# A change to a kernel

A Trainium2 kernel in raw Bass for eight cores. Each change is traced through the code before it is run; then its result is given, and at the end why.

## The inputs

From the reference program:

~~~python
kernel_name = 'mk_seq_preln_d1_jaxref_1024_8058e7'
def setup_inputs(seed: int = 0):
    np.random.seed(seed)
    _w = jnp.asarray
    def _L0_attn_setup():
        import jax, jax.numpy as jnp
        import numpy as np
        import math
        HIDDEN = 1024
        HEADS = 16
        HEAD_DIM = HIDDEN // HEADS
        NUM_FEATURES = 64
        B, N = (4, 4096)
        def _feature_map(x, rf):
            proj = jnp.einsum('bhnd,fd->bhnf', x, rf) / jnp.sqrt(jnp.float32(NUM_FEATURES))
            norm = jnp.linalg.norm(x, axis=-1, keepdims=True)
            return jnp.exp(proj - norm)
        key = jax.random.key(seed)
        ks = jax.random.split(key, 5)
        x = jax.random.normal(ks[0], (B, N, HIDDEN), dtype=jnp.float32)
        w_qkv = jax.random.normal(ks[1], (3 * HIDDEN, HIDDEN), dtype=jnp.float32) / math.sqrt(HIDDEN)
        w_out = jax.random.normal(ks[2], (HIDDEN, HIDDEN), dtype=jnp.float32) / math.sqrt(HIDDEN)
        b_out = jnp.zeros((HIDDEN,), dtype=jnp.float32)
        random_features = jax.random.normal(ks[3], (NUM_FEATURES, HEAD_DIM), dtype=jnp.float32)
        return {'x': x, 'w_qkv': w_qkv, 'w_out': w_out, 'b_out': b_out, 'random_features': random_features}
    _L0_attn_in = _L0_attn_setup()
    def _L0_ffn_setup():
        import jax, jax.numpy as jnp
        import numpy as np
        HIDDEN = 1024
        INTER = 4096
        key = jax.random.key(seed)
        k1, k2, k3, k4, k5 = jax.random.split(key, 5)
        hidden_states = jax.random.normal(k1, (4, 2048, HIDDEN), dtype=jnp.float32)
        W1 = jax.random.normal(k2, (HIDDEN, INTER), dtype=jnp.float32) * (1.0 / np.sqrt(HIDDEN))
        b1 = jax.random.normal(k3, (INTER,), dtype=jnp.float32) * 0.02
        W2 = jax.random.normal(k4, (INTER, HIDDEN), dtype=jnp.float32) * (1.0 / np.sqrt(INTER))
        b2 = jax.random.normal(k5, (HIDDEN,), dtype=jnp.float32) * 0.02
        return {'hidden_states': hidden_states, 'W1': W1, 'b1': b1, 'W2': W2, 'b2': b2}
    _L0_ffn_in = _L0_ffn_setup()
    _d = {
        "L0_attn_x": _L0_attn_in["x"],
        "L0_attn_w_qkv": _L0_attn_in["w_qkv"],
        "L0_attn_w_out": _L0_attn_in["w_out"],
        "L0_attn_b_out": _L0_attn_in["b_out"],
        "L0_attn_random_features": _L0_attn_in["random_features"],
        "L0_ffn_W1": _L0_ffn_in["W1"],
        "L0_ffn_b1": _L0_ffn_in["b1"],
        "L0_ffn_W2": _L0_ffn_in["W2"],
        "L0_ffn_b2": _L0_ffn_in["b2"],
    }
    _x0 = _d["L0_attn_x"]
    _d["L0_attn_x"] = jax.random.normal(jax.random.fold_in(jax.random.key(seed), 1), (8, 2048, 1024), dtype=_x0.dtype)
    del _x0
    return _d
~~~

## The kernel

This version passes the check below. Parts that the changes do not touch are left out, as marked.

~~~python
import math
import numpy as np
from contextlib import ExitStack
import concourse.bass as bass
import concourse.mybir as mybir
from concourse.bass_utils import run_bass_kernel_spmd
F32 = mybir.dt.float32
BF16 = mybir.dt.bfloat16
AF = mybir.ActivationFunctionType
OP = mybir.AluOpType
NCORES = 8
D = 1024
T = 2048
INTER = 4096
C1 = 512
NC1 = T // C1
TH = 1024
NTH = T // TH
# ... lines 19 to 25 stand in the diff
DVE_SEMS = ("dve_init", "dve_zero", "dve_xsq", "dve_msq", "dve_var", "dve_sub", "dve_u", "dve_ksq",
            "dve_kpre", "dve_kvs", "dve_ssb", "dve_qsq", "dve_den", "dve_rec", "dve_qn", "dve_m",
            "dve_x2", "dve_l2q", "dve_l2m", "dve_l2v", "dve_l2s", "dve_u2", "dve_acc", "dve_o")
DMA_SEMS = ("d_bias", "d_x0a", "d_x0b", "d_x0c", "d_x0d", "d_wka", "d_wkb", "d_wkc", "d_wkd", "d_obk", "d_obq", "d_rf", "d_wva", "d_wvb", "d_x1", "d_x2",
            "d_x3", "d_expf", "d_wq", "d_wo", "d_xr0", "d_xr1", "d_xr2", "d_xr3", "d_w1a", "d_w1b",
            "d_w2a", "d_w2b", "d_o0", "d_o1", "d_o2")
def build_nc():
    nc = bass.Bass("TRN2", target_bir_lowering=False)
    xs = nc.dram_tensor("xs", [NC1 * 128, 8 * C1], F32, kind="ExternalInput").ap()
    wk = nc.dram_tensor("wk", [4 * 128, 2048], F32, kind="ExternalInput").ap()
    wv = nc.dram_tensor("wv", [2 * 128, 4096], F32, kind="ExternalInput").ap()
    wq = nc.dram_tensor("wq", [128, 8192], F32, kind="ExternalInput").ap()
# ... lines 38 to 47 stand in the diff
    outT = nc.dram_tensor("outT", [D, T], F32, kind="ExternalOutput").ap()
    def rows(ap, k):
        return ap[128 * k:128 * k + 128, :]
    outT_r = outT.rearrange("(j p) t -> p j t", p=128)
    with ExitStack() as es:
        S = {n: es.enter_context(nc.semaphore(n))
             for n in PE_SEMS + ACT_SEMS + DVE_SEMS + DMA_SEMS}
        def sbuf(n, sh, dt, stack=es):
            return stack.enter_context(nc.sbuf_tensor(n, sh, dt))
        cst = sbuf("cst", [128, 8], F32)
# ... lines 58 to 69 stand in the diff
        scols = sbuf("s_cols", [128, 256], BF16)
        first = sbuf("first", [128, 1], F32)
        nrmk = sbuf("nrmk", [128, 64], F32)
        nrmk2 = sbuf("nrmk2", [128, 64], F32)
        Mt = [sbuf(f"Mt{i}", [128, C1], BF16) for i in range(2)]
        Rt = [sbuf(f"Rt{i}", [128, C1], BF16) for i in range(2)]
        Vt = sbuf("Vt", [128, C1], F32)
# ... lines 77 to 81 left out
        rRb = [sbuf(f"rRb{i}", [128, C1], BF16) for i in range(2)]
        U = sbuf("u", [128, 8 * T], BF16)
        qt = sbuf("qt_sb", [128, 8 * T], BF16)
        wqb = sbuf("wq_bf", [128, 8 * D], BF16)
        h_sb = wqb
        q_c = sbuf("q_c", [128, 8 * C1], BF16)
        sqb = sbuf("sqb", [128, 8 * C1], BF16)
        xb2 = [sqb, q_c]
        with ExitStack() as ea:
            xst = [sbuf(f"xst{i}", [128, 8 * C1], BF16, ea) for i in range(2)]
            wkb = sbuf("wk_bf", [128, 8 * D], BF16, ea)
            wvb = sbuf("wv_bf", [128, 8 * D], BF16, ea)
            k_c = sbuf("k_c", [128, 8 * C1], BF16, ea)
            kpre = [sbuf(f"kpre{i}", [128, D], F32, ea) for i in range(2)]
        with ExitStack() as ea:
            sbuf("pad0", [128, 16 * C1], BF16, ea)
            wob = sbuf("woutT_bf", [128, 8 * D], BF16, ea)
        x2 = sbuf("x2_sb", [128, 8 * T], F32)
        with ExitStack() as ea:
            kp_c = sbuf("kp_c", [128, 4 * D], BF16, ea)
            v_c = sbuf("v_c", [128, 4 * D], BF16, ea)
        with ExitStack() as ea:
            Mb = sbuf("M_bf", [128, 8 * D], BF16, ea)
        ostg = [sbuf(f"ostg{i}", [128, TH], F32) for i in range(3)]
        PA = es.enter_context(nc.psum_tensor("PA", [128, 1024], F32))
        PB = es.enter_context(nc.psum_tensor("PB", [128, 1024], F32))
        PC = es.enter_context(nc.psum_tensor("PC", [128, 1024], F32))
        PD = es.enter_context(nc.psum_tensor("PD", [128, 1024], F32))
        def half(ps, k):
            return ps[:, 512 * k:512 * k + 512]
        A0, A1 = half(PA, 0), half(PA, 1)
        B0, B1 = half(PB, 0), half(PB, 1)
        K0, K1 = half(PC, 0), half(PC, 1)
        D0, D1 = half(PD, 0), half(PD, 1)
# ... lines 116 to 121 stand in the diff
        W2g = [qt[:, 8192:12288], qt[:, 12288:16384]]
        def cols8(ap):
            return ap.rearrange("p (j t) -> p j t", j=8)
        def piece(buf, c, k, n=1):
            return buf[:, c * 4096 + k * C1:c * 4096 + (k + n) * C1]
        def blk(buf, k, n=1):
# ... lines 128 to 133 stand in the diff
        def pe_prog(t):
            def mm(out, lhsT, rhs, k, n):
                return t.matmul(out, lhsT, rhs, start=k == 0, stop=k == n - 1)
            def warm(n):
                for _ in range(n):
                    t.matmul(B0, ones[:], piece(U, 3, 0), start=True, stop=True)
            def ln1_first():
                t.wait_ge(S["dve_init"], N_INIT)
                warm(14)
                for q in range(5):
                    if q < 4:
                        t.wait_ge(S["d_x0" + "abcd"[q]], 16)
                        for dc in (2 * q, 2 * q + 1):
                            i = mm(D0, ones[:], blk(xst[0], dc), dc, 8)
                        if q == 3:
                            i.then_inc(S["pe_sum"], 1)
                    if q > 0:
                        t.wait_ge(S["dve_xsq"], q)
                        for dc in (2 * q - 2, 2 * q - 1):
                            i = mm(D1, ones[:], piece(U, 0, dc), dc, 8)
                i.then_inc(S["pe_ssq"], 1)
                warm(14)
            def ln1_sum(c):
# ... lines 157 to 159 left out
                for dc in range(8):
                    i = mm(D0, ones[:], blk(xst[c % 2], dc), dc, 8)
                i.then_inc(S["pe_sum"], 1)
            def ln1_ssq(c):
# ... lines 164 to 167 left out
                for dc in range(8):
                    i = mm(D1, ones[:], piece(U, c, dc), dc, 8)
                i.then_inc(S["pe_ssq"], 1)
            def key_group(c, j):
# ... lines 172 to 176 left out
                for dc in range(8):
                    if j == 0:
                        if c == 0:
                            t.wait_ge(S["dve_u"], dc + 1)
                        elif dc % 4 == 0:
                            t.wait_ge(S["dve_u"], u_done(c) - 1 + dc // 4)
                    i = mm(BIG[j % 2], wkb[:, j // 2 * 2048 + dc * 256 + j % 2 * 128:
                                               j // 2 * 2048 + dc * 256 + j % 2 * 128 + 128],
                           piece(U, c, dc), dc, 8)
                i.then_inc(S["pe_k"], 1)
            def value_group(c, k):
# ... lines 188 to 191 left out
                elif n == 4:
# ... lines 193 to 195 left out
                elif c > 0:
                    t.wait_ge(S["dve_kvs"], c)
                for dc in range(8):
                    i = mm(EXP[k % 2],
# ... lines 200 to 202 left out
            def key_norms(c):
# ... lines 204 to 209 left out
                for s4 in range(4):
                    for j in range(8):
                        i = mm(D0[:, s4 * 16:(s4 + 1) * 16],
                               sqb[:, j * C1 + s4 * 128:j * C1 + (s4 + 1) * 128],
                               obkb[:, 16 * j:16 * (j + 1)], j, 8)
                i.then_inc(S["pe_nk"], 1)
            def key_features(c, s4):
                n = 4 * c + s4
                if n == 0:
                    t.wait_ge(S["d_rf"], 16)
                else:
                    t.wait_ge(S["dve_kpre"], n)
# ... lines 222 to 228 stand in the diff
                t.wait_ge(S["act_v"], 8 * c + 8)
                for p in range(8):
                    for s4 in range(4):
                        i = mm(PB[:, p * 128:(p + 1) * 128],
                               v_c[:, s4 * D + p * 128:s4 * D + (p + 1) * 128],
                               kp_c[:, s4 * D + p * 128:s4 * D + (p + 1) * 128], s4, 4)
# ... lines 235 to 238 left out
                for p in range(8):
                    for s4 in range(4):
                        i = mm(D1[:, p:p + 1], kp_c[:, s4 * D + p * 128:s4 * D + (p + 1) * 128],
                               onec[:, 0:1], s4, 4)
                i.then_inc(S["pe_ks"], 1)
            def query_group(c, j):
# ... lines 245 to 247 left out
                if n >= 2:
                    t.wait_ge(S["act_q"], n - 1)
                else:
                    t.wait_ge(S["act_k"], 31 + n)
                for dc in range(8):
                    i = mm(BIG[j % 2], wqb[:, dc * D + j * 128:dc * D + (j + 1) * 128],
                           piece(U, c, dc), dc, 8)
                i.then_inc(S["pe_q"], 1)
            def query_norms(c):
                t.wait_ge(S["dve_qsq"], 8 * c + 8)
                t.wait_ge(S["act_nk"], NC1)
                if c > 0:
                    t.wait_ge(S["act_e1"], c)
                else:
# ... lines 262 to 287 stand in the diff
                    t.wait_ge(S["act_sc"], 4)
                    t.wait_ge(S["dve_ssb"], NC1)
                else:
                    t.wait_ge(S["dve_den"], c)
                t.wait_ge(S["act_qt"], 8 * c + 8)
                for p in range(8):
                    a, g = divmod(p, 4)
# ... lines 295 to 310 stand in the diff
            def out_group(c, j):
                n = 8 * c + j
                if n == 0:
                    t.wait_ge(S["dve_m"], 8)
                if j == 0:
                    t.wait_ge(S["dve_qn"], 8 * c + 8)
                if n < 2:
                    t.wait_ge(S["act_q"], 31 + n)
                elif n < 10:
# ... lines 320 to 325 stand in the diff
                    i = mm(out_bank(c, j), Mb[:, p * D + j * 128:p * D + (j + 1) * 128],
                           piece(qt, c, p), p, 8)
                i.then_inc(S["pe_out"], 1)
            def ln2_sum(i):
                t.wait_ge(S["act_xb"], 8 * i + 8)
                if i == 0:
# ... lines 332 to 334 left out
                for j in range(8):
                    m = mm(D0, ones[:], blk(xb2[i % 2], j), j, 8)
                m.then_inc(S["pe_l2s"], 1)
            def ln2_ssq(i):
# ... lines 339 to 343 left out
                for j in range(8):
                    m = mm(D1, ones[:], piece(U, i, j), j, 8)
                m.then_inc(S["pe_l2q"], 1)
            def ffn_up(gp, th, gg):
                n0 = 16 * gp + 8 * th + 4 * gg
                if th == 0:
                    t.wait_ge(S["d_w1a" if gg == 0 else "d_w1b"], 16 * (gp + 1))
                if gp == 0 and gg == 0:
                    t.wait_ge(S["dve_u2"], 4 * th + 4)
                for ic in range(4):
                    n = n0 + ic
                    if n == 0:
                        t.wait_ge(S["dve_qn"], 32)
                    elif n == 1:
# ... lines 358 to 360 left out
                    ps = PB if ic % 2 == 0 else PA
                    for dc in range(8):
                        for r in range(2):
                            m = mm(half(ps, r),
                                   W1g[gg][:, dc * 512 + ic * 128:dc * 512 + (ic + 1) * 128],
                                   piece(U, 2 * th + r, dc), dc, 8)
                    m.then_inc(S["pe_f1"], 1)
            def ffn_down(gp, th):
                b0 = 16 * gp + 8 * th
                if th == 0:
                    t.wait_ge(S["d_w2a"], 16 * (gp + 1))
                    t.wait_ge(S["d_w2b"], 16 * (gp + 1))
                for j in range(8):
                    n = b0 + j
                    ps = PC if j % 2 == 0 else PD
                    if n == 0:
                        t.wait_ge(S["dve_x2"], 32)
                    elif n == 1:
                        t.wait_ge(S["act_l2m"], NC1)
                        t.wait_ge(S["dve_l2v"], NC1)
                    elif n - 1 <= 48:
# ... lines 382 to 387 stand in the diff
                        for r in range(2):
                            m = mm(half(ps, r),
                                   W2g[icg // 4][:, (icg % 4) * 1024 + j * 128:
                                                 (icg % 4) * 1024 + (j + 1) * 128],
                                   h_sb[:, icg * 1024 + r * 512:icg * 1024 + (r + 1) * 512], icg, 8)
                    m.then_inc(S["pe_f2"], 1)
            ln1_first()
            for c in range(NC1):
                for j in range(8):
# ... lines 397 to 399 left out
                    if 0 < c < NC1 - 1:
                        if j == 3:
                            ln1_sum(c + 1)
                        elif j == 5:
                            ln1_ssq(c + 1)
                for k in range(8):
                    value_group(c, k)
                    if k == 1:
                        key_norms(c)
                    if k % 2 == 1:
                        key_features(c, k // 2)
                    if c == 0 and k == 2:
                        ln1_sum(1)
# ... lines 413 to 419 stand in the diff
                    else:
                        out_group(s - 4, j)
                    if s == 0 and j == 1:
                        key_value(NC1 - 1)
                    if j == 0:
                        if 2 <= s <= 5:
                            denom(s - 2)
                        if 1 <= s <= 4:
                            query_norms(s - 1)
                    if s == 0 and j >= 5:
# ... lines 430 to 438 stand in the diff
                    if s >= 5:
                        if j == 1:
                            ln2_sum(s - 5)
                        elif j == 3:
                            ln2_ssq(s - 5)
            for gp in range(NG // 2):
                for th in range(NTH):
                    ffn_up(gp, th, 0)
                    if gp == 0 and th == 0:
                        ln2_sum(3)
                        ln2_ssq(3)
                    ffn_up(gp, th, 1)
                    ffn_down(gp, th)
        def act_prog(s):
            def mean(c):
                s.wait_ge(S["pe_sum"], c + 1)
                s.mul(Mt[c % 2][:], D0, cst[:, 0:1]).then_inc(S["act_mean"], 1)
# ... lines 456 to 464 left out
            def key_copy(c, j):
# ... lines 466 to 469 left out
                s.copy(out=blk(k_c, j), in_=BIG[j % 2]).then_inc(S["act_k"], 1)
            def value_copy(c, k):
# ... lines 472 to 475 left out
                s.copy(out=v_c[:, s4 * D + r * 512:s4 * D + (r + 1) * 512],
                       in_=EXP[k % 2]).then_inc(S["act_v"], 1)
            def key_norms(c):
                s.wait_ge(S["pe_nk"], c + 1)
                s.activation(out=nrmk[:], in_=D0[:, 0:64], func=AF.Ln).then_inc(S["act_nk"], 1)
# ... lines 481 to 485 left out
            def key_exp(c, s4):
# ... lines 487 to 489 left out
                s.activation(out=kp_c[:, s4 * D:(s4 + 1) * D], in_=kpre[s4 % 2][:],
                             func=AF.Exp).then_inc(S["act_kp"], 1)
            def query_copy(c, j):
                s.wait_ge(S["pe_q"], 8 * c + j + 1)
                if c > 0:
                    s.wait_ge(S["pe_qp"], 8 * (c - 1) + j + 1)
                    if j == 0:
                        s.wait_ge(S["dve_qsq"], 8 * c)
                s.copy(out=blk(q_c, j), in_=BIG[j % 2]).then_inc(S["act_q"], 1)
            def query_exp(c, p):
                s.wait_ge(S["pe_qp"], 8 * c + p + 1)
                s.activation(out=piece(qt, c, p), in_=PROJ[p % 2], func=AF.Exp,
                             scale=cst[:, 2:3]).then_inc(S["act_qt"], 1)
            def query_norm(c, step):
                if step == 0:
                    s.wait_ge(S["pe_nq"], c + 1)
                    s.activation(out=nq[:], in_=D0, func=AF.Ln).then_inc(S["act_e1"], 1)
                elif step == 1:
# ... lines 508 to 516 left out
            def recip_copy(c):
                s.wait_ge(S["dve_rec"], 2 * c + 2)
                if c >= 2:
                    s.wait_ge(S["pe_ex"], 8 * (c - 1))
                s.copy(out=rRb[c % 2][:], in_=rR[:]).then_inc(S["act_rr"], 1)
            def x2_copy(c, j):
                s.wait_ge(S["dve_x2"], 8 * c + j + 1)
                if j == 0:
                    if c == 0:
                        s.wait_ge(S["pe_nq"], NC1)
                    elif c == 1:
                        s.wait_ge(S["pe_qp"], 32)
                        s.wait_ge(S["dve_qsq"], 32)
                    else:
                        s.wait_ge(S["dve_u2"], 2 * (c - 2) + 2)
                        s.wait_ge(S["pe_l2s"], c - 1)
                s.copy(out=blk(xb2[c % 2], j), in_=piece(x2, c, j)).then_inc(S["act_xb"], 1)
            def ln2_mean(i):
                s.wait_ge(S["pe_l2s"], i + 1)
                if i >= 2:
                    s.wait_ge(S["dve_l2s"], 2 * (i - 2) + 2)
                s.mul(Mt[i % 2][:], D0, cst[:, 0:1]).then_inc(S["act_l2m"], 1)
# ... lines 539 to 550 left out
            s.activation(out=msq[:], in_=D0, func=AF.Square,
                         scale=cst[:, 0:1]).then_inc(S["act_m0"], 1)
            rstd(0)
            for c in range(NC1):
# ... lines 555 to 570 left out
                    rstd(1)
                key_exp(c, 1)
                value_copy(c, 5)
                value_copy(c, 6)
                key_exp(c, 2)
                value_copy(c, 7)
# ... lines 577 to 597 stand in the diff
                                           [64, 4, 8])).then_inc(S["act_sc"], 1)
                    if 1 <= sl <= 4 and 2 <= j <= 4:
                        query_norm(sl - 1, j - 2)
                    if 2 <= sl <= 5 and j == 3:
                        recip_copy(sl - 2)
                    if sl >= 4 and j >= 1:
                        x2_copy(sl - 4, j - 1)
                    if sl >= 5:
                        if j == 2:
                            ln2_mean(sl - 5)
                        elif j == 5:
                            ln2_rstd(sl - 5)
                if sl >= 4:
                    x2_copy(sl - 4, 7)
            s.wait_ge(S["d_bias"], 48)
            for n in range(64):
# ... lines 614 to 616 left out
                gp, k = divmod(n, 16)
                ps = PB if n % 2 == 0 else PA
                s.wait_ge(S["pe_f1"], n + 1)
                if n >= 8 and n % 8 == 0:
                    s.wait_ge(S["pe_f2"], n)
                g = 2 * gp + (k % 8) // 4
                s.activation(out=h_sb[:, (n % 8) * 1024:(n % 8 + 1) * 1024], in_=ps[:],
                             func=AF.Relu,
                             bias=b1s[:, g * 4 + n % 4:g * 4 + n % 4 + 1]).then_inc(S["act_h"], 1)
        def dve_prog(v):
            def init(ap, val):
                v.memset(ap, val).then_inc(S["dve_init"], 1)
            def x_square(c):
                v.wait_ge(S[f"d_x{c}"], 16)
                for h in range(2):
                    a = blk(xst[c % 2], 4 * h, 4)
                    v.tensor_mul(piece(U, c, 4 * h, 4), a, a).then_inc(S["dve_xsq"], 1)
# ... lines 634 to 637 left out
            def variance(c):
# ... lines 639 to 643 left out
                v.scalar_tensor_tensor(out=Vt[:], in0=D1, scalar=cst[:, 0:1], in1=msq[:],
                                       op0=OP.mult, op1=OP.subtract).then_inc(S["dve_var"], 1)
            def center(c):
                for h in range(2):
                    a = cols8(blk(xst[c % 2], 0, 8))[:, 4 * h:4 * h + 4]
                    v.tensor_sub(a, a, Mt[c % 2][:, None, :].broadcast_to(
                        [128, 4, C1])).then_inc(S["dve_sub"], 1)
            def scale(c):
                v.wait_ge(S["act_rstd"], c + 1)
                for h in range(2):
                    v.wait_ge(S["dve_sub"], u_done(c) - 1 + h)
                    v.tensor_mul(cols8(piece(U, c, 0, 8))[:, 4 * h:4 * h + 4],
                                 cols8(blk(xst[c % 2], 0, 8))[:, 4 * h:4 * h + 4],
                                 Rt[c % 2][:, None, :].broadcast_to(
                                     [128, 4, C1])).then_inc(S["dve_u"], 1)
            def key_square(c, j):
# ... lines 660 to 662 left out
                v.tensor_mul(blk(sqb, j), blk(k_c, j), blk(k_c, j)).then_inc(S["dve_ksq"], 1)
            def key_exponent(c, s4):
# ... lines 665 to 668 left out
                v.scalar_tensor_tensor(
# ... lines 670 to 674 left out
                    op0=OP.mult, op1=OP.subtract).then_inc(S["dve_kpre"], 1)
            def kv_add(c):
                v.wait_ge(S["pe_kv"], c + 1)
                if c == 0:
                    v.tensor_copy(out=kvs[:], in_=PB[:]).then_inc(S["dve_kvs"], 1)
                else:
                    v.wait_ge(S["dve_kvs"], c)
                    v.tensor_add(kvs[:], kvs[:], PB[:]).then_inc(S["dve_kvs"], 1)
                v.wait_ge(S["pe_ks"], c + 1)
                if c == 0:
                    v.tensor_copy(out=ssb[:], in_=D1[:, 0:8]).then_inc(S["dve_ssb"], 1)
                else:
                    v.wait_ge(S["dve_ssb"], c)
                    v.tensor_add(ssb[:], ssb[:], D1[:, 0:8]).then_inc(S["dve_ssb"], 1)
            def query_square(c, j):
                v.wait_ge(S["act_q"], 8 * c + j + 1)
                if j == 0:
                    if c == 0:
                        v.wait_ge(S["pe_nk"], NC1)
                    else:
                        v.wait_ge(S["pe_nq"], c)
# ... lines 696 to 702 stand in the diff
                if c > 0:
                    v.wait_ge(S["dve_rec"], 2 * c)
                v.tensor_add(rD[:], D1, rE[c % 2][:]).then_inc(S["dve_den"], 1)
            def recip(c, h):
                hs = slice(256 * h, 256 * h + 256)
                v.wait_ge(S["dve_den"], c + 1)
# ... lines 709 to 717 stand in the diff
                    v.wait_ge(S[f"d_xr{c}"], 16)
                v.scalar_tensor_tensor(out=piece(x2, c, j), in0=out_bank(c, j),
                                       scalar=bout[:, j:j + 1], in1=piece(x2, c, j),
                                       op0=OP.add, op1=OP.add).then_inc(S["dve_x2"], 1)
            def ln2_square(i, h):
                v.wait_ge(S["act_xb"], 8 * i + 4 * h + 4)
                a = blk(xb2[i % 2], 4 * h, 4)
                v.tensor_mul(piece(U, i, 4 * h, 4), a, a).then_inc(S["dve_l2q"], 1)
# ... lines 726 to 730 left out
            def ln2_variance(i):
                v.wait_ge(S["pe_l2q"], i + 1)
                v.wait_ge(S["dve_l2m"], i + 1)
                v.scalar_tensor_tensor(out=Vt[:], in0=D1, scalar=cst[:, 0:1], in1=msq[:],
                                       op0=OP.mult, op1=OP.subtract).then_inc(S["dve_l2v"], 1)
            def ln2_center(i, h):
                a = cols8(blk(xb2[i % 2], 0, 8))[:, 4 * h:4 * h + 4]
# ... lines 738 to 740 left out
            def ln2_scale(i, h):
                v.wait_ge(S["act_l2r"], i + 1)
                v.wait_ge(S["dve_l2s"], 2 * i + h + 1)
                v.tensor_mul(cols8(piece(U, i, 0, 8))[:, 4 * h:4 * h + 4],
                             cols8(blk(xb2[i % 2], 0, 8))[:, 4 * h:4 * h + 4],
# ... lines 746 to 748 left out
            for i, val in enumerate([1e-5, 0.125, math.log(1e-6), 0.5, -0.5]):
# ... lines 750 to 752 left out
            init(piece(U, 3, 0), 0.0)
            for q in range(4):
                v.wait_ge(S["d_x0" + "abcd"[q]], 16)
                a = blk(xst[0], 2 * q, 2)
                v.tensor_mul(piece(U, 0, 2 * q, 2), a, a).then_inc(S["dve_xsq"], 1)
            def first_center(dc):
                v.tensor_sub(blk(xst[0], dc), blk(xst[0], dc), Mt[0][:]).then_inc(S["dve_sub"], 1)
# ... lines 760 to 762 left out
            variance(0)
            for dc in range(2, 6):
                first_center(dc)
            v.wait_ge(S["act_rstd"], 1)
            for dc in range(8):
                v.wait_ge(S["dve_sub"], dc + 1)
# ... lines 769 to 775 stand in the diff
            x_square(1)
            key_exponent(0, 0)
            key_exponent(0, 1)
            mean_square(1)
            variance(1)
            center(1)
# ... lines 782 to 803 left out
            for sl in range(8):
                ln = sl - 5
# ... lines 806 to 808 left out
                for j in range(8):
                    if sl < 4:
                        query_square(sl, j)
                    else:
                        residual(sl - 4, j)
                    if sl == 0 and j == 1:
                        kv_add(NC1 - 1)
                    if sl == 0 and j >= 5:
                        fold_copy(j - 5)
                    if sl == 1 and j < 5:
                        fold_copy(j + 3)
                    if 2 <= sl <= 5:
                        if j == 0:
                            denom(sl - 2)
# ... lines 823 to 834 stand in the diff
                            ln2_center(ln, 0)
                        elif j == 3:
                            ln2_center(ln, 1)
                        elif j == 4:
                            ln2_variance(ln)
                        elif j == 6:
                            ln2_scale(ln, 0)
                        elif j == 7:
# ... lines 843 to 850 left out
            ln2_scale(3, 1)
            v.wait_ge(S["d_bias"], 48)
            x2v = x2.ap().rearrange("p (c j t) -> p c j t", c=4, j=8)
            for gp in range(NG // 2):
                for th in range(NTH):
                    for j in range(8):
# ... lines 857 to 862 stand in the diff
                            v.wait_ge(S["act_xb"], 16 * th + 16)
                        elif gp > 0:
                            v.wait_ge(S["dve_acc"], n - 15)
                        if gp < NG // 2 - 1:
                            v.tensor_add(xs, xs, ps).then_inc(S["dve_acc"], 1)
                        else:
                            k = 8 * th + j
                            if k >= 3:
                                v.wait_ge(S[f"d_o{k % 3}"], 16 * (k // 3))
                            v.scalar_tensor_tensor(
                                out=ostg[k % 3].ap().rearrange("p (c t) -> p c t", c=2), in0=ps,
                                scalar=b2s[:, j:j + 1], in1=xs,
                                op0=OP.add, op1=OP.add).then_inc(S["dve_o"], 1)
        def pool_prog(g):
            def load(out, in_, sem):
                g.dma_start(out=out, in_=in_).then_inc(S[sem], 16)
            for q in range(4):
                load(blk(xst[0], 2 * q, 2), rows(xs, 0)[:, 1024 * q:1024 * q + 1024],
                     "d_x0" + "abcd"[q])
            for q in range(4):
                load(wkb[:, 2048 * q:2048 * q + 2048], rows(wk, q), "d_wk" + "abcd"[q])
            load(obkb[:], obk, "d_obk")
            load(rf2b[:], rf2, "d_rf")
            load(wvb[:, 0:4096], rows(wv, 0), "d_wva")
            load(xst[1][:], rows(xs, 1), "d_x1")
            load(wvb[:, 4096:8192], rows(wv, 1), "d_wvb")
            load(obqb[:], obq_h, "d_obq")
            load(expfb[:], expf_h, "d_expf")
            g.wait_ge(S["dve_u"], u_done(0))
            g.wait_ge(S["pe_sum"], 1)
            load(xst[0][:], rows(xs, 2), "d_x2")
# ... lines 894 to 896 left out
            load(xst[1][:], rows(xs, 3), "d_x3")
            g.wait_ge(S["pe_k"], 32)
            load(wob[:], wout, "d_wo")
            def load_w1(k):
                load(W1g[k % 2], rows(w1, k), "d_w1a" if k % 2 == 0 else "d_w1b")
            def load_w2(k):
                load(W2g[k % 2], rows(w2, k), "d_w2a" if k % 2 == 0 else "d_w2b")
            for c in range(4):
                g.wait_ge(S["pe_out"], 8 * c + 8)
# ... lines 906 to 909 left out
            for gp in range(NG // 2 - 1):
                for gg in range(2):
                    g.wait_ge(S["pe_f1"], 16 * gp + 12 + 4 * gg)
                    load_w1(2 * gp + 2 + gg)
                g.wait_ge(S["pe_f2"], 16 * gp + 16)
                load_w2(2 * gp + 2)
                load_w2(2 * gp + 3)
        def sp_prog(q):
# ... lines 918 to 920 left out
            q.dma_start(out=b2s[:], in_=b2_h).then_inc(S["d_bias"], 16)
            def load_residual(c):
                q.dma_start(out=piece(x2, c, 0, 8), in_=rows(xs, c)).then_inc(S[f"d_xr{c}"], 16)
            q.wait_ge(S["dve_u"], u_done(3))
            q.wait_ge(S["pe_sum"], NC1)
            load_residual(0)
            q.wait_ge(S["pe_v"], 32)
            load_residual(2)
            q.wait_ge(S["pe_kp"], 16)
            q.wait_ge(S["act_kp"], 16)
            q.wait_ge(S["dve_ksq"], 32)
# ... lines 932 to 946 stand in the diff
            block.scalar(act_prog)
            block.vector(dve_prog)
            block.gpsimd(pool_prog)
            block.sync(sp_prog)
    return nc
def kernel(L0_attn_x, L0_attn_w_qkv, L0_attn_w_out, L0_attn_b_out,
           L0_attn_random_features, L0_ffn_W1, L0_ffn_b1, L0_ffn_W2, L0_ffn_b2):
    x = np.asarray(L0_attn_x, dtype=np.float32)
    wqkvT = np.ascontiguousarray(np.asarray(L0_attn_w_qkv, np.float32).T)
    woutT = np.ascontiguousarray(np.asarray(L0_attn_w_out, np.float32).T)
    w1 = np.ascontiguousarray(np.asarray(L0_ffn_W1, np.float32))
    w2 = np.ascontiguousarray(np.asarray(L0_ffn_W2, np.float32))
    rf = np.asarray(L0_attn_random_features, np.float32)
# ... lines 960 to 982 stand in the diff
    nc = build_nc()
    wq, wk, wv = (wqkvT[:, i * D:(i + 1) * D] for i in range(3))
    def tiled(w, cols):
        return np.ascontiguousarray(w.reshape(w.shape[0] // 128, 128, -1, cols).transpose(
            2, 1, 0, 3)).reshape(-1, w.shape[0] // 128 * cols)
    shared = {
        "wk": tiled(wk, 256), "wv": tiled(wv, 512), "wq": tiled(wq, D), "wout": tiled(woutT, D),
        "w1": tiled(w1, GI),
        "w2": np.ascontiguousarray(w2.reshape(NG, 4, 128, D).transpose(0, 2, 1, 3)).reshape(-1, 4 * D),
        "rf2": rf2, "obk": obk, "obq": obq, "expf": expf, "bout": bout_h, "b1": b1_h, "b2": b2_h,
    }
    in_maps = []
    for c in range(NCORES):
        in_maps.append({"xs": tiled(np.ascontiguousarray(x[c].T), C1), **shared})
    res = run_bass_kernel_spmd(nc, in_maps, core_ids=list(range(NCORES)))
    out = np.stack([np.ascontiguousarray(r["outT"].T) for r in res.results], axis=0)
    return out
~~~

## The check

Each version is built for the chip and then run in the instruction-level simulator with its race detector on. The run must end, and the outputs must be finite and agree with the reference within bounds. A version can fail by a data race, a semaphore race, a deadlock, NaN or inf, wrong values, a read of memory that it has not written, or a refusal by the build. The simulator fills memory that was never written with NaN and refuses most reads of bytes that still belong to an earlier tile. The race detector takes semaphore waits and drains, with what follows from them, as order. Queue order serves between TensorE's matmuls and transposes, except in the row-tile case below; on another engine it does not order a compute instruction's write after an earlier compute instruction's read, whatever the distance. It also counts as data races, when nothing orders them, two engines on one PSUM bank and 32-partition quadrant, reads included; two matmuls from different row tiles of one tiling mode into one bank and quadrant; and two Pool instructions in which different Q7 cores both read or both write the same 16 partitions, the cores being counted from each operand's start partition. A wait on an engine's compute instruction covers its earlier compute instructions. Most reads of SBUF or PSUM bytes last written under another tensor's name are refused, padding included.

## Change 1, to the kernel above

~~~diff
--- before.py
+++ after.py
@@ -19,7 +19,7 @@
 NG = 8
 GI = INTER // NG
 PE_SEMS = ("pe_sum", "pe_ssq", "pe_k", "pe_v", "pe_nk", "pe_kp", "pe_kv", "pe_ks", "pe_q", "pe_nq",
-           "pe_qp", "pe_den", "pe_ex", "pe_m", "pe_out", "pe_l2s", "pe_l2q", "pe_f1", "pe_f2")
+           "pe_qp", "pe_den", "pe_ex", "pe_m", "pe_out", "pe_l2s", "pe_l2q", "pe_f1", "pe_f2", "pe_last")
 ACT_SEMS = ("act_mean", "act_m0", "act_lnv", "act_rstd", "act_k", "act_v", "act_nk", "act_nk2", "act_kp",
             "act_q", "act_qt", "act_e1", "act_e2", "act_e3", "act_sc", "act_kvb", "act_rr",
             "act_xb", "act_l2m", "act_l2v", "act_l2r", "act_h")
@@ -38,10 +38,10 @@
     wout = nc.dram_tensor("wout", [128, 8192], F32, kind="ExternalInput").ap()
     w1 = nc.dram_tensor("w1", [NG * 128, 4096], F32, kind="ExternalInput").ap()
     w2 = nc.dram_tensor("w2", [NG * 128, 4096], F32, kind="ExternalInput").ap()
-    rf2 = nc.dram_tensor("rf2", [128, 128], F32, kind="ExternalInput").ap()
+    rf2 = nc.dram_tensor("rf2", [128, 256], F32, kind="ExternalInput").ap()
     obk = nc.dram_tensor("obk", [128, 128], F32, kind="ExternalInput").ap()
     expf_h = nc.dram_tensor("expf", [128, 1024], F32, kind="ExternalInput").ap()
-    obq_h = nc.dram_tensor("obq", [128, 64], F32, kind="ExternalInput").ap()
+    obq_h = nc.dram_tensor("obq", [128, 128], F32, kind="ExternalInput").ap()
     bout_h = nc.dram_tensor("bout", [128, 8], F32, kind="ExternalInput").ap()
     b1_h = nc.dram_tensor("b1", [128, 32], F32, kind="ExternalInput").ap()
     b2_h = nc.dram_tensor("b2", [128, 8], F32, kind="ExternalInput").ap()
@@ -58,12 +58,12 @@
         bout = sbuf("bout_sb", [128, 8], F32)
         b1s = sbuf("b1_sb", [128, 32], F32)
         b2s = sbuf("b2_sb", [128, 8], F32)
-        rf2b = sbuf("rf2_bf", [128, 128], BF16)
+        rf2b = sbuf("rf2_bf", [128, 256], BF16)
         obkb = sbuf("obk_bf", [128, 128], BF16)
         ones = sbuf("ones_bf", [128, 128], BF16)
         onec = sbuf("onec_bf", [128, 8], BF16)
         expfb = sbuf("expf_bf", [128, 1024], BF16)
-        obqb = sbuf("obq_bf", [128, 64], BF16)
+        obqb = sbuf("obq_bf", [128, 128], BF16)
         kvs = sbuf("KV_sb", [128, 1024], F32)
         kvb = sbuf("KV_bf", [128, 1024], BF16)
         ssb = sbuf("s_sb", [128, 8], F32)
@@ -116,6 +116,7 @@
         BIG = [A0, A1]
         PROJ = [K0, K1]
         EXP = [B0, B1]
+        FOUR = [B0, B1, K0, K1]
         def out_bank(c, j):
             return [A0, A1][j % 2] if c == 0 else [A0, A1, K0, K1][j % 4]
         W1g = [qt[:, 0:4096], qt[:, 4096:8192]]
@@ -128,6 +129,7 @@
             return buf[:, k * C1:(k + n) * C1]
         def u_done(c):
             return 8 + 2 * c
+        LAST = ((0, 512), (512, 768), (768, 1024))
         def value_part(c, k):
             return (k % 4, k // 4) if c == 0 else (k // 2, k % 2)
         N_INIT = 9
@@ -222,7 +224,7 @@
                 for p in range(8):
                     i = t.matmul(PC[:, p * 128:(p + 1) * 128],
                                  k_c[:, p * C1 + s4 * 128:p * C1 + (s4 + 1) * 128],
-                                 rf2b[:], start=True, stop=True)
+                                 rf2b[:, 128 * (p % 2):128 * (p % 2) + 128], start=True, stop=True)
                 i.then_inc(S["pe_kp"], 1)
             def key_value(c):
                 t.wait_ge(S["act_kp"], 4 * c + 4)
@@ -262,26 +264,42 @@
                     t.wait_ge(S["d_obq"], 16)
                 for j in range(8):
                     a, g = divmod(j, 4)
-                    i = mm(D0[32 * g:32 * g + 32, :], obqb[:, 32 * a:32 * a + 32], blk(sqb, j), a, 2)
+                    o = 64 * (j % 2) + 32 * a
+                    i = mm(D0[32 * g:32 * g + 32, :], obqb[:, o:o + 32], blk(sqb, j), a, 2)
                 i.then_inc(S["pe_nq"], 1)
             def query_features(c, p):
                 n = 8 * c + p
-                t.wait_ge(S["act_q"], n + 1)
-                if n >= 2:
-                    t.wait_ge(S["act_qt"], n - 1)
+                t.wait_ge(S["act_q"], n + 2)
+                if n > 0:
+                    t.wait_ge(S["act_qt"], n)
                 else:
                     t.wait_ge(S["dve_kpre"], 4 * NC1)
-                t.matmul(PROJ[p % 2], rf2b[:], blk(q_c, p), start=True,
-                         stop=True).then_inc(S["pe_qp"], 1)
-            def fold(p):
-                if p == 0:
-                    t.wait_ge(S["act_kvb"], 2)
+                if c >= 1 and p == 6:
+                    t.wait_ge(S["dve_qn"], 8 * (c - 1) + 2)
+                elif c >= 2 and p == 0:
+                    t.wait_ge(S["dve_qn"], 8 * (c - 2) + 6)
+                for k in range(2):
+                    for a in range(2):
+                        rows = slice(64 * a, 64 * a + 64)
+                        to = slice(64 * (a ^ k), 64 * (a ^ k) + 64)
+                        i = t.matmul(PROJ[k][to, :], rf2b[rows, rows], blk(q_c, p + k)[rows, :],
+                                     start=True, stop=True)
+                i.then_inc(S["pe_qp"], 2)
+            def fold(n):
+                p, r = n - n % 2, n % 2
+                if n == 0:
+                    t.wait_ge(S["act_kvb"], 4)
                     t.wait_ge(S["d_wo"], 16)
                 else:
-                    t.wait_ge(S["dve_m"], p)
-                for r in range(2):
-                    i = t.matmul(EXP[r], kvb[:, p * 128:(p + 1) * 128],
-                                 wob[:, p * D + r * 512:p * D + (r + 1) * 512], start=True, stop=True)
+                    t.wait_ge(S["dve_m"], n)
+                for k in range(2):
+                    for a in range(2):
+                        rows = slice(64 * a, 64 * a + 64)
+                        to = slice(64 * (a ^ k), 64 * (a ^ k) + 64)
+                        c0 = (p + k) * 128 + 64 * (a ^ k)
+                        i = t.matmul(EXP[k][to, :], kvb[rows, c0:c0 + 64],
+                                     wob[rows, (p + k) * D + r * 512:(p + k) * D + (r + 1) * 512],
+                                     start=True, stop=True)
                 i.then_inc(S["pe_m"], 1)
             def denom(c):
                 if c == 0:
@@ -295,16 +313,22 @@
                     i = mm(D1[32 * g:32 * g + 32, :], scols[:, 32 * p:32 * (p + 1)],
                            piece(qt, c, p), a, 2)
                 i.then_inc(S["pe_den"], 1)
+            def expand_four(c, h):
+                if c == 0 and h == 0:
+                    t.wait_ge(S["d_expf"], 16)
+                    t.wait_ge(S["dve_m"], 8)
+                else:
+                    t.wait_ge(S["dve_qn"], 8 * c + 4 * h)
+                t.wait_ge(S["act_rr"], c + 1)
+                t.wait_ge(S["act_qt"], 8 * (c + 1) + 6 + 2 * h)
+                for g in range(4):
+                    p, rows = 4 * h + g, slice(32 * g, 32 * g + 32)
+                    t.matmul(FOUR[g], expfb[rows, p * 128:(p + 1) * 128], rRb[c % 2][rows, :],
+                             start=True, stop=True).then_inc(S["pe_ex"], 1)
             def expand(c, p):
-                n = 8 * c + p
-                if n == 0:
-                    t.wait_ge(S["d_expf"], 16)
                 if p == 0:
                     t.wait_ge(S["act_rr"], c + 1)
-                if n >= 2:
-                    t.wait_ge(S["dve_qn"], n - 1)
-                else:
-                    t.wait_ge(S["dve_m"], 8)
+                t.wait_ge(S["dve_qn"], 8 * c + max(p - 1, 0))
                 rows = slice(32 * (p % 4), 32 * (p % 4) + 32)
                 t.matmul(EXP[p % 2], expfb[rows, p * 128:(p + 1) * 128], rRb[c % 2][rows, :],
                          start=True, stop=True).then_inc(S["pe_ex"], 1)
@@ -320,6 +344,7 @@
                     t.wait_ge(S["dve_x2"], n - 1)
                 elif n < 12:
                     t.wait_ge(S["act_qt"], 32)
+                    t.wait_ge(S["dve_qn"], 24)
                 else:
                     t.wait_ge(S["dve_x2"], n - 3)
                 for p in range(8):
@@ -382,6 +407,14 @@
                         t.wait_ge(S["dve_acc"], n - 1)
                     else:
                         t.wait_ge(S["dve_o"], n - 1 - 48)
+                    if n == 63:
+                        for k, (c0, c1) in enumerate(LAST):
+                            for icg in range(8):
+                                m = mm(ps[:, c0:c1], W2g[icg // 4][:, (icg % 4) * 1024 + j * 128:
+                                                                   (icg % 4) * 1024 + (j + 1) * 128],
+                                       h_sb[:, icg * 1024 + c0:icg * 1024 + c1], icg, 8)
+                            m.then_inc(S["pe_last"], 1)
+                        continue
                     for icg in range(8):
                         if j == 0 and icg in (0, 7):
                             t.wait_ge(S["act_h"], b0 + (7 if icg == 0 else 8))
@@ -413,7 +446,7 @@
                         ln1_ssq(1)
             for s in range(8):
                 for j in range(8):
-                    if 1 <= s <= 4:
+                    if 1 <= s <= 4 and j % 2 == 0:
                         query_features(s - 1, j)
                     if s < 4:
                         query_group(s, j)
@@ -430,9 +463,8 @@
                         fold(j - 5)
                     if s == 1 and j < 5:
                         fold(j + 3)
-                    if 2 <= s <= 4 and j >= 4:
-                        expand(s - 2, 2 * (j - 4))
-                        expand(s - 2, 2 * (j - 4) + 1)
+                    if 2 <= s <= 4 and j in (5, 7):
+                        expand_four(s - 2, (j - 5) // 2)
                     if s == 6 and 1 <= j <= 4:
                         expand(3, 2 * (j - 1))
                         expand(3, 2 * (j - 1) + 1)
@@ -577,21 +609,24 @@
                 key_exp(c, 3)
             for sl in range(8):
                 for j in range(8):
-                    if 1 <= sl <= 4:
+                    if 1 <= sl <= 4 and j % 2 == 0:
                         query_exp(sl - 1, j)
+                        query_exp(sl - 1, j + 1)
                     if sl < 4:
                         query_copy(sl, j)
                     if sl == 0 and j == 3:
                         s.wait_ge(S["dve_ssb"], NC1)
-                        s.wait_ge(S["dve_zero"], 2)
+                        s.wait_ge(S["dve_zero"], 1)
                         sc_v = scols.ap().rearrange("p (k g n m a) -> p k g n m a", k=2, g=4, n=8,
                                                     m=2)
-                        kb = kvb.ap().rearrange("p (g c) -> p g c", c=128)
-                        ks = kvs.ap().rearrange("p (g c) -> p g c", c=128)
+                        kb = kvb.ap().rearrange("p (g k c) -> p g k c", k=2, c=128)
+                        ks = kvs.ap().rearrange("p (g k c) -> p g k c", k=2, c=128)
                         for a in range(2):
                             rows = slice(64 * a, 64 * a + 64)
-                            s.copy(out=kb[rows, :, rows], in_=ks[rows, :, rows]).then_inc(
-                                S["act_kvb"], 1)
+                            for k in range(2):
+                                cols = slice(64 * (a ^ k), 64 * (a ^ k) + 64)
+                                s.copy(out=kb[rows, :, k, cols], in_=ks[rows, :, k, cols]).then_inc(
+                                    S["act_kvb"], 1)
                             for k in range(2):
                                 s.copy(out=sc_v[rows, k, :, :, k, a],
                                        in_=ssb[rows, 4 * k:4 * k + 4, None].broadcast_to(
@@ -696,7 +731,11 @@
                 v.tensor_mul(blk(sqb, j), blk(q_c, j), blk(q_c, j)).then_inc(S["dve_qsq"], 1)
             def fold_copy(p):
                 v.wait_ge(S["pe_m"], p + 1)
-                v.tensor_copy(out=Mb[:, p * D:(p + 1) * D], in_=PB[:]).then_inc(S["dve_m"], 1)
+                p0, r = p - p % 2, p % 2
+                v.tensor_copy(
+                    out=Mb[:, p0 * D:(p0 + 2) * D].rearrange("p (k o) -> p k o", k=2)[
+                        :, :, r * 512:(r + 1) * 512],
+                    in_=PB.ap().rearrange("p (k o) -> p k o", k=2)).then_inc(S["dve_m"], 1)
             def denom(c):
                 v.wait_ge(S["pe_den"], c + 1)
                 v.wait_ge(S["act_e3"], c + 1)
@@ -709,9 +748,9 @@
                 if c > 0:
                     v.wait_ge(S["act_rr"], c)
                 v.reciprocal(out=rR[:, hs], in_=rD[:, hs]).then_inc(S["dve_rec"], 1)
-            def normalise(c, p):
+            def normalise(c, p, bank):
                 v.wait_ge(S["pe_ex"], 8 * c + p + 1)
-                v.tensor_mul(piece(qt, c, p), EXP[p % 2], piece(qt, c, p)).then_inc(S["dve_qn"], 1)
+                v.tensor_mul(piece(qt, c, p), bank, piece(qt, c, p)).then_inc(S["dve_qn"], 1)
             def residual(c, j):
                 v.wait_ge(S["pe_out"], 8 * c + j + 1)
                 if j == 0:
@@ -769,7 +808,6 @@
                 v.tensor_mul(piece(U, 0, dc), blk(xst[0], dc), Rt[0][:]).then_inc(S["dve_u"], 1)
                 if dc < 2:
                     first_center(6 + dc)
-            v.memset(kvb[:], 0.0).then_inc(S["dve_zero"], 1)
             v.memset(scols[:], 0.0).then_inc(S["dve_zero"], 1)
             for j in range(8):
                 key_square(0, j)
@@ -823,12 +861,12 @@
                             recip(sl - 2, 0)
                         elif j == 1:
                             recip(sl - 2, 1)
-                    if 2 <= sl <= 4 and j >= 4:
-                        normalise(sl - 2, 2 * (j - 4))
-                        normalise(sl - 2, 2 * (j - 4) + 1)
+                    if 2 <= sl <= 4 and j in (5, 7):
+                        for g in (2, 3, 0, 1):
+                            normalise(sl - 2, 2 * (j - 5) + g, FOUR[g])
                     if sl == 6 and 1 <= j <= 4:
-                        normalise(3, 2 * (j - 1))
-                        normalise(3, 2 * (j - 1) + 1)
+                        normalise(3, 2 * (j - 1), EXP[0])
+                        normalise(3, 2 * (j - 1) + 1, EXP[1])
                     if ln >= 0:
                         if j == 2:
                             ln2_mean_square(ln)
@@ -857,6 +895,17 @@
                         n = 16 * gp + 8 * th + j
                         ps = (PC if j % 2 == 0 else PD).ap().rearrange("p (c t) -> p c t", c=2)
                         xs = x2v[:, 2 * th:2 * th + 2, j, :]
+                        if n == 63:
+                            for k, (c0, c1) in enumerate(LAST):
+                                v.wait_ge(S["pe_last"], k + 1)
+                                if k == 0:
+                                    v.wait_ge(S["dve_acc"], n - 15)
+                                    v.wait_ge(S["d_o0"], 80)
+                                v.scalar_tensor_tensor(
+                                    out=ostg[0][:, c0:c1], in0=PD[:, c0:c1], scalar=b2s[:, j:j + 1],
+                                    in1=x2v[:, 2 + c0 // 512, j, c0 % 512:c0 % 512 + c1 - c0],
+                                    op0=OP.add, op1=OP.add).then_inc(S["dve_o"], 1)
+                            continue
                         v.wait_ge(S["pe_f2"], n + 1)
                         if gp == 0 and j == 0:
                             v.wait_ge(S["dve_x2"], 16 * th + 16)
@@ -932,15 +981,18 @@
             load_residual(3)
             q.wait_ge(S["pe_m"], 8)
             load_residual(1)
-            for th in range(NTH):
-                for j in range(8):
-                    k = 8 * th + j
-                    q.wait_ge(S["dve_o"], k + 1)
-                    if k >= 3:
-                        q.wait_ge(S[f"d_o{k % 3}"], 16 * (k // 3))
-                    q.dma_start(out=outT_r[:, j, th * TH:(th + 1) * TH],
-                                in_=ostg[k % 3][:]).then_inc(S[f"d_o{k % 3}"], 16)
-            for b, n in ((0, 6), (1, 5), (2, 5)):
+            for k in range(15):
+                th, j = divmod(k, 8)
+                q.wait_ge(S["dve_o"], k + 1)
+                if k >= 3:
+                    q.wait_ge(S[f"d_o{k % 3}"], 16 * (k // 3))
+                q.dma_start(out=outT_r[:, j, th * TH:(th + 1) * TH],
+                            in_=ostg[k % 3][:]).then_inc(S[f"d_o{k % 3}"], 16)
+            for k, (c0, c1) in enumerate(LAST):
+                q.wait_ge(S["dve_o"], 16 + k)
+                q.dma_start(out=outT_r[:, 7, TH + c0:TH + c1],
+                            in_=ostg[0][:, c0:c1]).then_inc(S["d_o0"], 16)
+            for b, n in ((0, 8), (1, 5), (2, 5)):
                 q.wait_ge(S[f"d_o{b}"], 16 * n)
         with nc.Block() as block:
             block.tensor(pe_prog)
@@ -960,23 +1012,25 @@
     b_out = np.asarray(L0_attn_b_out, np.float32)
     b1 = np.asarray(L0_ffn_b1, np.float32)
     b2 = np.asarray(L0_ffn_b2, np.float32)
-    rf2 = np.zeros((128, 128), np.float32)
-    rf2[0:64, 0:64] = rf.T
-    rf2[64:128, 64:128] = rf.T
+    rf2 = np.zeros((128, 256), np.float32)
+    for a in range(2):
+        rf2[64 * a:64 * a + 64, 64 * a:64 * a + 64] = rf.T
+        rf2[64 * a:64 * a + 64, 192 - 64 * a:256 - 64 * a] = rf.T
     obk = np.zeros((128, 128), np.float32)
     for p in range(8):
-        obk[0:64, 16 * p + 2 * p] = 1.0
-        obk[64:128, 16 * p + 2 * p + 1] = 1.0
+        obk[0:64, 16 * p + 2 * p + p % 2] = 1.0
+        obk[64:128, 16 * p + 2 * p + 1 - p % 2] = 1.0
     expf = np.zeros((128, 1024), np.float32)
     for p in range(8):
         r = 32 * (p % 4) + 2 * (p // 4)
         expf[r, p * 128:p * 128 + 64] = 1.0
         expf[r + 1, p * 128 + 64:(p + 1) * 128] = 1.0
-    obq = np.zeros((2, 64, 2, 8, 2, 2), np.float32)
+    obq = np.zeros((2, 64, 2, 2, 8, 2, 2), np.float32)
     for a in range(2):
-        for k in range(2):
-            obq[a, :, k, :, k, a] = 1.0
-    obq = np.ascontiguousarray(obq.reshape(128, 64))
+        for odd in range(2):
+            for k in range(2):
+                obq[a, :, odd, k, :, k, a ^ odd] = 1.0
+    obq = np.ascontiguousarray(obq.reshape(128, 128))
     bout_h = np.ascontiguousarray(b_out.reshape(8, 128).T)
     b1_h = np.ascontiguousarray(b1.reshape(32, 128).T)
     b2_h = np.ascontiguousarray(b2.reshape(8, 128).T)
~~~

### Trace

1. Hunks in order.
- `pe_last` joins `PE_SEMS`.
- `rf2` grows to 256 columns and `obq` to 128, in DRAM and SBUF (384 B more per partition).
- `FOUR = [B0, B1, K0, K1]`; `LAST` cuts 1024 columns into (0,512), (512,768), (768,1024).
- `key_features` uses the odd variant of `rf2b` for odd p.
- `query_norms` picks obqb columns by parity. `query_features` handles a pair with four 64-row tiles into K0 and K1, and `pe_qp` rises by 2.
- `fold(n)` works on pairs in 64-row tiles into B0/B1; `expand_four` uses four banks; `expand` gets new waits; `out_group` adds `dve_qn` 24.
- `ffn_down` splits n=63 into three groups in PD with `pe_last`.
- The slot loop calls the new forms. ACT issues two exps per even j and copies only the kvb blocks at cols 64*(a^k), diagonal for even p and off-diagonal for odd p; the kvb memset is gone.
- DVE: `fold_copy` by pairs, `normalise` with a bank argument, three last adds into `ostg[0]`. SP: 15 stores plus three partial ones.
- Host: `rf2`, `obk`, `obq` rebuilt.

2. Layout for odd p. `rf2[64a:64a+64, 192-64a:256-64a]` puts head 0 at local columns 64:128 and head 1 at 0:64, so odd p has its features swapped. Query side: k=1 writes `to` = 64*(a^1), the same swap. `obk[0:64, 16p+2p+p%2]` moves the key norm to feature order. `obq[a,:,odd,k,:,k,a^odd]` has column odd*64+k*32+4n+2k+(a^odd), which agrees with `o = 64*(j%2)+32a` and with scols' `k, a` position. `expf` indexes by feature half. Consistent throughout.

3. Is every kvb byte read by `fold` written, with the memset removed? ACT writes `kb[rows, :, k, cols]` with cols 64*(a^k); fold reads rows a, columns (p+k)*128+64*(a^k), the same blocks. `act_kvb` gets 2*2 = 4 increments and fold waits for 4. `dve_zero` drops to one increment and the printed wait to 1. Closed.

4. Row tiles. In `query_features`, rows 0:64 write K0[0:64] and K1[64:128]; rows 64:128 write K0[64:128] and K1[0:64]. Different row tiles thus land in different quadrants of each bank, and a given quadrant always has the same row tile in later calls. `fold` has the same pattern in B0 and B1. `expand_four` gives row tile g its own bank `FOUR[g]`. In `expand(3, p)`, p=2 writes B0 from another row tile than p=0, but waits for `dve_qn` 25, so normalise(3,0) has read p=0's output. Closed.

5. `fold_copy(n)`: p0 = n - n%2, so n=0,1 fill blocks 0 and 1 with r=0 then 1; n=6,7 fill blocks 6 and 7. Input is [128,2,512] over PB, output the same shape. fold(n) waits for `dve_m` n, so PB is free. All of Mb is written at `dve_m` 8, which out_group awaits.

6. K0/K1 shared between projection and expansion. s=2, j=5: `expand_four(0,0)` waits for `act_qt` 14, so exps (1,0..5) have left K0/K1. j=6: query_features(1,6) waits for `dve_qn` 2; DVE's order is g = 2,3,0,1, so the first two reads are K0 and K1. j=7: expand_four(0,1) waits for `act_qt` 16 and `dve_qn` 4. s=3, j=0: query_features(2,0) waits for `dve_qn` 6, again K0 and K1 of the second half. s=4, j=6: `dve_qn` 18 likewise. out_group n=10,11 into K0/K1 waits for `act_qt` 32 and `dve_qn` 24. Closed.

7. Could those waits form a cycle? At s=2, DVE's normalise at j=5 follows query_square(2,5), which needs query_copy(2,5), which needs query_group(2,5), issued before expand_four(0,0). That expansion needs recip_copy(0) at ACT j=3 and exps of j=4, both earlier. At s=4, DVE's residual(0,5) needs out_group(0,5), also ahead of expand_four(2,0); its `act_qt` 30 comes from ACT j=4. query_copy waits such as `pe_qp` 8(c-1)+j+1 are met in pairs. No cycle appears.

8. The increment of 2: `pe_qp` goes 0, 2, 4; query_exp's waits for p+1 and p+2 are both met by the one completion. The Trainium skill's overview names compute increments of 1 but does not show a refusal of larger ones. A small doubt remains.

9. Last tile, stores. n=63 is k=15, ostg[0]. DVE waits for `d_o0` 80; earlier users are k=0,3,6,9,12, five times 16 = 80. SP's final wait is 16*8 = 128 = five plus three stores. The three pieces write disjoint columns. `dve_acc` n-15 = 48 covers the accumulations. Closed.

10. Last tile, PSUM. j=7 is odd, so `ps` is PD. PD is [128,1024] fp32, two banks: columns 0:512 (D0) and 512:1024 (D1). LAST's pieces 1 and 2, (512,768) and (768,1024), are both in D1. Does `start=True` of piece 2 damage piece 1? The Trainium skill's PSUM page says only bits are cleared, not data, and piece 1 has finished accumulating, so values survive.

11. Is DVE's read of piece 1 kept away from PE's writes of piece 2? PE runs, for k=1, eight matmuls and `m.then_inc(S["pe_last"], 1)` (value 2), and then at once starts k=2 into PD[:,768:1024]; no wait stands inside that loop. DVE at k=1 does `v.wait_ge(S["pe_last"], k + 1)`, i.e. 2, and reads `in0=PD[:, c0:c1]` = PD[:,512:768]. It does not wait for `pe_last` 3, and PE does not wait for `dve_o`. So the read of D1 on all four quadrants is unordered with eight matmuls writing D1 on the same quadrants. The PSUM page states that collisions go by bank and quadrant, disjoint columns included. Nothing later orders them: DVE's piece 0 add may delay piece 1 in time, but it adds no semaphore order.

12. Piece 0 for comparison: DVE reads D0 after `pe_last` 1 while PE writes D1, another bank, which is allowed. Piece 2's read follows `pe_last` 3. Only piece 1 is exposed.

13. Weighing. The layout change, pairing and bank sharing close on their waits. The certain fault is the last tile: columns 512:768 are read by DVE while 768:1024 of the same bank are written by PE with no order between them. The values could still come out right, but the detector counts this pair on every schedule. The increment by 2 is a minor possibility of refusal. The forecast is a PSUM bank conflict reported as a data race.

Verdict before the run: it fails with a data race (chance of passing: 5 in 100).

### Result

The version failed with a data race.

~~~text
PsumBankConflict: PSUM bank conflict (core 0): DVE READ(PD) and the earlier PE WRITE(PD) both use PSUM bank 7, partitions 0-31, and nothing orders them: the earlier instruction is PE instruction #3940 and engine DVE is only synchronized with PE instructions through #3932.
Prior Instruction I-4480 :  PE Matmult out=[dt.float32@PD_set+768:[[1024, 128], [1, 256]]] in=[dt.bfloat16@wq_bf_set+7936:[[8192, 128], [1, 256]], dt.bfloat16@qt_sb_set+16256:[[16384, 128], [1, 128]]] start_tensor_calc=False stop_tensor_calc=True tile_size=(128, 128) tile_position=(0, 0)  update:S[pe_last]++1
Current Instruction I-5914 : DVE TensorScalarPtr out=[dt.float32@ostg0_set+512:[[1024, 128], [1, 256]]] in=[dt.float32@PD_set+512:[[1024, 128], [1, 256]], dt.float32@b2_sb_set+7:[[8, 128], [1, 1]], dt.float32@x2_sb_set+15872:[[16384, 128], [1, 256]]] op0=AluOpType.add reverse0=False op1=AluOpType.add reverse1=False apply_transpose=False is_tensor_scalar_addr=False is_scalar_tensor_tensor=True is_tensor_tensor_scan=False negate_second_output=False  update:S[dve_o]++1
~~~

## Trying a fix

Step 11 found this fault: DVE's read of `PD` columns 512 to 767 (I-5914) meets PE's write at `PD_set+768` (I-4480) in bank 7. The third piece needs another bank. `PA` is free, and using it keeps the overlap that a longer DVE wait would remove.

~~~diff
--- before.py
+++ after.py
@@ -131,4 +131,5 @@
             return 8 + 2 * c
         LAST = ((0, 512), (512, 768), (768, 1024))
+        LAST_PS = (PD, PD, PA)
         def value_part(c, k):
             return (k % 4, k // 4) if c == 0 else (k // 2, k % 2)
@@ -411,5 +412,5 @@
                         for k, (c0, c1) in enumerate(LAST):
                             for icg in range(8):
-                                m = mm(ps[:, c0:c1], W2g[icg // 4][:, (icg % 4) * 1024 + j * 128:
+                                m = mm(LAST_PS[k][:, c0:c1], W2g[icg // 4][:, (icg % 4) * 1024 + j * 128:
                                                                    (icg % 4) * 1024 + (j + 1) * 128],
                                        h_sb[:, icg * 1024 + c0:icg * 1024 + c1], icg, 8)
@@ -903,5 +904,5 @@
                                     v.wait_ge(S["d_o0"], 80)
                                 v.scalar_tensor_tensor(
-                                    out=ostg[0][:, c0:c1], in0=PD[:, c0:c1], scalar=b2s[:, j:j + 1],
+                                    out=ostg[0][:, c0:c1], in0=LAST_PS[k][:, c0:c1], scalar=b2s[:, j:j + 1],
                                     in1=x2v[:, 2 + c0 // 512, j, c0 % 512:c0 % 512 + c1 - c0],
                                     op0=OP.add, op1=OP.add).then_inc(S["dve_o"], 1)
~~~

DVE reads the second piece in `PD` while PE writes the third in `PA`, so no bank is shared. PE has waited for `act_h` 64 in `ffn_down` at j = 0, after ACT's last read of `PA`, and no later `ffn_up` uses it. DVE reads `PA` only after `pe_last` 3. Counts and space are unchanged. The remaining risk is a value error that the race hid, since the layout of odd pairs was rebuilt in many places. Chance of passing: 92 in 100.

The patched version passed the check.

The run confirms that the bank conflict is gone and that the values the race might have hidden agree; the patched version was not run on a chip. The patch cures the fault and gives up nothing: no wait is added, and the second piece's add may still overlap the third piece's matmuls. `PB` would have served as well, since ACT's reads of it are covered by the same `act_h` wait.

## Why change 1 failed

The case is decided by a rule of the PSUM page of the Trainium skill: two engines must be ordered per bank and 32-partition quadrant, even at disjoint columns. In the passing kernel one `pe_f2` increment followed the whole tile and DVE waited for it, so no PE write was still to come.

A chip would be harmed where the accesses overlap: the page measures a `PSUM_COLLISION` error and wrong read data.

The trace in hindsight. Step 11 decided it, and step 12's restriction to piece 1 also holds.

A recount gives the same numbers as steps 4, 6, 7 and 9: `d_o0` 5 × 16 = 80 and 16 × 8 = 128, `dve_acc` 48, `act_qt` 14 and 30, `dve_qn` 18 and 25.

Step 8's doubt over `then_inc(S["pe_qp"], 2)` is settled for the check, since the patched version keeps that increment. Step 7's "No cycle appears" rested partly on left-out lines; the patched version's pass bears it out.

To carry over. When a PSUM tile is split so that another engine drains one piece while PE fills the next, check that the piece being read and every piece that may be written meanwhile lie in different 2 KiB banks (or quadrants), or that a wait separates the two accesses. Disjoint columns are not enough.
